# Reordered prologue of a fused two-layer GNN kernel: block normalisation, window tables, first gathered rows, accumulator clearing and edge prefetch across the engines

A Trainium2 kernel in raw Bass, reviewed for correctness before it was run.

## The reference

~~~python
import numpy as np
import jax
import jax.numpy as jnp
def _softmax(x, axis=-1):
    return jax.nn.softmax(x, axis=axis)
def _gelu(x):
    return jax.nn.gelu(x, approximate=True)
def _silu(x):
    return jax.nn.silu(x)
def _sigmoid(x):
    return jax.nn.sigmoid(x)
def _layernorm(x, axis=-1, eps=1e-05):
    m = jnp.mean(x, axis=axis, keepdims=True)
    v = jnp.var(x, axis=axis, keepdims=True)
    return (x - m) / jnp.sqrt(v + eps)
def _scatter_add(tgt, idx, src, axis=0):
    return tgt.at[idx].add(src)
def _segment_sum(src, seg, n):
    return jax.ops.segment_sum(src, seg, n)
kernel_name = 'mk_gnn_preln_d2_gnn_r8_48917a'
def setup_inputs(seed: int=0):
    np.random.seed(seed)
    _w = jnp.asarray
    def _rec_inputs():
        import jax
        import jax.numpy as jnp
        _gk = jax.random.key(seed)
        x = -0.0003713 + 1 * jax.random.normal(jax.random.fold_in(_gk, 1), (12500, 128), jnp.float32)
        src = jax.random.randint(jax.random.fold_in(_gk, 2), (200000,), 0, 12500, jnp.int32)
        dst = jnp.minimum((12500 * jax.random.uniform(jax.random.fold_in(_gk, 3), (200000,)) ** 2.0).astype(jnp.int32), 99999)
        _o = jnp.argsort(dst, stable=True)
        src = src[_o]
        dst = dst[_o]
        edge_attr_64 = -8.16379e-05 + 0.999858 * jax.random.normal(jax.random.fold_in(_gk, 12), (200000, 64), jnp.float32)
        edge_weight = jax.random.uniform(jax.random.fold_in(_gk, 14), (200000,), jnp.float32, 0.0, 0.999999)
        return (x, src, dst, edge_attr_64, edge_weight)
    x, src, dst, edge_attr_64, edge_weight = _rec_inputs()
    def _L0_gnn_setup():
        import jax, jax.numpy as jnp
        import numpy as np
        N_NODES = 12500
        N_EDGES = 200000
        IN_FEATS = 128
        OUT_FEATS = 128
        EDGE_HIDDEN = 64
        key = jax.random.key(seed)
        ks = jax.random.split(key, 7)
        h = jax.random.normal(ks[0], (N_NODES, IN_FEATS), dtype=jnp.float32)
        edge_feat = jax.random.normal(ks[1], (N_EDGES, EDGE_HIDDEN), dtype=jnp.float32)
        src = jax.random.randint(ks[2], (N_EDGES,), 0, N_NODES)
        dst = jax.random.randint(ks[3], (N_EDGES,), 0, N_NODES)
        stdv = 1.0 / np.sqrt(OUT_FEATS)
        stdv_e = 1.0 / np.sqrt(IN_FEATS)
        weight = jax.random.uniform(ks[4], (IN_FEATS, OUT_FEATS), minval=-stdv, maxval=stdv, dtype=jnp.float32)
        weight_edge = jax.random.uniform(ks[5], (EDGE_HIDDEN, IN_FEATS), minval=-stdv_e, maxval=stdv_e, dtype=jnp.float32)
        bias = jax.random.uniform(ks[6], (OUT_FEATS,), minval=-stdv, maxval=stdv, dtype=jnp.float32)
        return {'h': h, 'edge_feat': edge_feat, 'src': src, 'dst': dst, 'num_nodes': N_NODES, 'weight': weight, 'weight_edge': weight_edge, 'bias': bias}
    _L0_gnn_all = _L0_gnn_setup()
    _L0_gnn_in = {k: v for k, v in _L0_gnn_all.items() if k in ('weight', 'weight_edge', 'bias')}
    del _L0_gnn_all
    def _L1_gnn_setup():
        import jax, jax.numpy as jnp
        import numpy as np
        N = 12500
        E = 200000
        IN_CH = 128
        OUT_CH = 128
        def gcn_conv(x, edge_index, edge_weight, W, b):
            n = x.shape[0]
            loop_idx = jnp.arange(n, dtype=edge_index.dtype)
            row = jnp.concatenate([edge_index[0], loop_idx])
            col = jnp.concatenate([edge_index[1], loop_idx])
            w = jnp.concatenate([edge_weight, jnp.ones((n,), dtype=edge_weight.dtype)])
            deg = jax.ops.segment_sum(w, col, num_segments=n)
            dinv = jnp.where(deg > 0, jax.lax.rsqrt(deg), 0.0)
            norm = dinv[row] * w * dinv[col]
            xw = x @ W
            msgs = xw[row] * norm[:, None]
            out = jax.ops.segment_sum(msgs, col, num_segments=n)
            return out + b
        key = jax.random.key(seed)
        k1, k2, k3, k4, k5 = jax.random.split(key, 5)
        x = jax.random.normal(k1, (N, IN_CH), dtype=jnp.float32)
        edge_index = jax.random.randint(k2, (2, E), 0, N, dtype=jnp.int64)
        edge_weight = jax.random.uniform(k3, (E,), dtype=jnp.float32)
        W = jax.random.normal(k4, (IN_CH, OUT_CH), dtype=jnp.float32) / np.float32(np.sqrt(IN_CH))
        b = jnp.zeros((OUT_CH,), dtype=jnp.float32)
        return {'x': x, 'edge_index': edge_index, 'edge_weight': edge_weight, 'W': W, 'b': b}
    _L1_gnn_all = _L1_gnn_setup()
    _L1_gnn_in = {k: v for k, v in _L1_gnn_all.items() if k in ('W', 'b')}
    del _L1_gnn_all
    return {'x': x, 'src': src, 'dst': dst, 'edge_attr_64': edge_attr_64, 'edge_weight': edge_weight, 'L0_gnn_weight': _L0_gnn_in['weight'], 'L0_gnn_weight_edge': _L0_gnn_in['weight_edge'], 'L0_gnn_bias': _L0_gnn_in['bias'], 'L1_gnn_W': _L1_gnn_in['W'], 'L1_gnn_b': _L1_gnn_in['b']}
def reference(x, src, dst, edge_attr_64, edge_weight, L0_gnn_weight, L0_gnn_weight_edge, L0_gnn_bias, L1_gnn_W, L1_gnn_b):
    import jax
    import jax.numpy as jnp
    def _L0_gnn_ref(h, edge_feat, src, dst, num_nodes, weight, weight_edge, bias):
        import jax, jax.numpy as jnp
        import numpy as np
        N_NODES = 12500
        N_EDGES = 200000
        IN_FEATS = 128
        OUT_FEATS = 128
        EDGE_HIDDEN = 64
        eh = edge_feat @ weight_edge
        m = eh + h[src]
        agg = jax.ops.segment_sum(m, dst, num_segments=num_nodes)
        deg = jax.ops.segment_sum(jnp.ones((dst.shape[0],), dtype=h.dtype), dst, num_segments=num_nodes)
        norm = jnp.clip(deg, 1.0, None) ** (-0.5)
        agg = agg * norm[:, None]
        out = agg @ weight + bias
        return jax.nn.relu(out)
    def _L1_gnn_ref(x, edge_index, edge_weight, W, b):
        import jax, jax.numpy as jnp
        import numpy as np
        N = 12500
        E = 200000
        IN_CH = 128
        OUT_CH = 128
        def gcn_conv(x, edge_index, edge_weight, W, b):
            n = x.shape[0]
            loop_idx = jnp.arange(n, dtype=edge_index.dtype)
            row = jnp.concatenate([edge_index[0], loop_idx])
            col = jnp.concatenate([edge_index[1], loop_idx])
            w = jnp.concatenate([edge_weight, jnp.ones((n,), dtype=edge_weight.dtype)])
            deg = jax.ops.segment_sum(w, col, num_segments=n)
            dinv = jnp.where(deg > 0, jax.lax.rsqrt(deg), 0.0)
            norm = dinv[row] * w * dinv[col]
            xw = x @ W
            msgs = xw[row] * norm[:, None]
            out = jax.ops.segment_sum(msgs, col, num_segments=n)
            return out + b
        return jax.nn.relu(gcn_conv(x, edge_index, edge_weight, W, b))
    edge_index = jnp.stack([src, dst])
    h = jnp.maximum(_layernorm(x, axis=-1), 0.0)
    x = x + _L0_gnn_ref(h, edge_attr_64, src, dst, 12500, L0_gnn_weight, L0_gnn_weight_edge, L0_gnn_bias)
    h = jnp.maximum(_layernorm(x, axis=-1), 0.0)
    x = x + _L1_gnn_ref(h, edge_index, edge_weight, L1_gnn_W, L1_gnn_b)
    return x
_drawn_inputs = setup_inputs
def setup_inputs(seed=0):
    import zlib
    import numpy as np
    out = dict(_drawn_inputs(seed))
    spreads = {'L1_gnn_b': (0.0, 0.1)}
    factors = {}
    for name, (base, spread) in spreads.items():
        noise = np.random.default_rng([zlib.crc32(name.encode()), seed]).standard_normal(out[name].shape)
        drawn = base * np.exp(spread * noise) if base else spread * noise
        out[name] = jnp.asarray(drawn.astype(out[name].dtype))
    for name, factor in factors.items():
        out[name] = (out[name] * factor).astype(out[name].dtype)
    return out
~~~

## The kernel before

This version passed the check below.

Parts that the change does not touch are left out, as marked.

~~~python
import concourse.bass as bass
from concourse import mybir
from contextlib import ExitStack
def gnn_two_layers(nc, x, src, dst, edge_attr, edge_w, w0, w0_edge, b0, w1, b1, out, h_tab, g_tab):
    f32 = mybir.dt.float32
    i32 = mybir.dt.int32
    ALU = mybir.AluOpType
    ACT = mybir.ActivationFunctionType
    AX = mybir.AxisListType
    P = 128
    N, D = x.shape
    E = src.shape[0]
    DE = edge_attr.shape[1]
    K = 4
    CH = K * P
    NC = E // CH
    TAIL = E - NC * CH
    TP = TAIL // K
    assert TP * K == TAIL and 0 < TP < P
    NCH = NC + 1
    U = 10
    IT = NC // U
    assert IT * U == NC
    EF = 5
    ES = 2
    HU = U // 2
    DX = DE + 2
    NB = -(-N // P)
    NT = N - (NB - 1) * P
    NP = (NB + 1) * P
    G = 7
    NG = NB // G
    assert NG * G == NB
    G4 = 4
    CUTS = [0, G, 3 * G, 7 * G, 11 * G, NB]
    NBT = len(CUTS) - 1
    ZP = 2
    HT = HU * K
    NM = IT + 1
    PAD = 64
    assert all((t * 147) >> 10 == t // G for t in range(NB + 1))
    RG = NC // P
    RR = NC - RG * P
    EPS = 1e-5
    ctx = ExitStack()
    with ctx:
        def sb(name, shape, dt=f32):
            return ctx.enter_context(nc.sbuf_tensor(name, shape, dt))
        def sem(name):
            return ctx.enter_context(nc.semaphore(name))
        agg = sb("agg", [P, 2, NP])
        xs = sb("xs", [P, NB, D])
        dst_tab = sb("dst_tab", [P, K, NCH])
        w_tab = sb("w_tab", [P, K, NCH])
        ring = sb("ring", [P, U, K * D])
        ef = sb("ef", [P, EF, K * DE])
        es = sb("es", [P, ES, K, DX])
        SS = sb("SS", [P, 3, K, P])
        S = SS[:, 0:2]
        SX = SS[:, 2]
        xrel = sb("xrel", [P, K])
        idx = sb("idx", [P, U, K], i32)
        MW = -(-(U + 1) // 4) * 4
        meta = sb("meta", [1, NM, MW], i32)
        ident = sb("ident", [P, P])
        w0_sb = sb("w0_sb", [P, D])
        w1_sb = sb("w1_sb", [P, D])
        wew = sb("wew", [P, D])
# ... lines 69 to 75 left out
        q = sb("q", [P, 2, G])
        scale = sb("scale", [P, G])
        shift = sb("shift", [P, G])
        dinv = sb("dinv", [P, NB])
        gbuf = SS[:, :, :, :].rearrange("p a k n -> p (a k n)")[:, 0:G * D].rearrange("p (g d) -> p g d", g=G)
        pre = SS[:, :, :, :].rearrange("p a k n -> p (a k n)")
# ... lines 82 to 85 left out
        weT = pre[:, 3 * P:3 * P + DE]
        packed_row = pre[0:1, 512:512 + NCH].bitcast(i32)
        least_row = pre[0:1, 512 + NCH:512 + 2 * NCH]
        least = [pre[0:1, 1296:1296 + NM + PAD], pre[0:1, 1296 + NM + PAD:1296 + 2 * (NM + PAD)]]
        group_i = pre[0:1, 448:448 + NM].bitcast(i32)
        group_s = pre[0:1, 25:25 + NM].bitcast(i32)
        ln = stage[:, :, :, :].rearrange("p g a n -> p (g a n)")
        stats0 = ln[:, 0:6 * NB].rearrange("p (b s) -> p b s", s=6)
        v0, r0, q0, u0, scale0, shift0 = (ln[:, (6 + n) * NB:(7 + n) * NB] for n in range(6))
        lx = ln[:, 12 * NB:12 * NB + 12 * U * K]
        stats_x = lx[:, 0:6 * U * K].rearrange("p (t s) -> p t s", s=6)
        vx, rx, qx, ux, scale_x, shift_x = (lx[:, (6 + n) * U * K:(7 + n) * U * K] for n in range(6))
        RL = 5 * CH
        assert 2 * RL <= NP
        rows_w = agg[:, 1, 0:RL].rearrange("p (g e) -> p g e", g=5)
        rows_d = agg[:, 1, RL:2 * RL].rearrange("p (g e) -> p g e", g=5)
        rows_di = agg[:, 1, RL:2 * RL].bitcast(i32).rearrange("p (g e) -> p g e", g=5)
        hbuf = agg[:, 0, 0:NB * P].rearrange("p (b d) -> p b d", d=D)
        bank = [ctx.enter_context(nc.psum_tensor(f"bank{i}", [P, 512], f32)) for i in range(8)]
        iota = bank[7][:, 0:P]
        win = [bank[0], bank[1]]
        winx = bank[2]
        tr = [bank[3], bank[4]]
        gt = [bank[5], bank[6]]
        ZB = [0, 0, 0, 1, 1, 2, 2]
# ... lines 111 to 115 left out
        degs = bank[6][:, 0:2 * G].rearrange("p (g j) -> p g j", j=2)
        x_in = [sem(f"x_in{g}") for g in range(NBT)]
        rows_zero = sem("rows_zero")
        x_zero = sem("x_zero")
# ... lines 120 to 126 left out
        meta_t = sem("meta_t")
        tab_t = sem("tab_t")
        tab_ok = sem("tab_ok")
        dchain = sem("dchain")
        var_ok = sem("var_ok")
        sqrt_ok = sem("sqrt_ok")
        affine_ok = sem("affine_ok")
        h_ready = sem("h_ready")
        h_out = [sem(f"h_out{g}") for g in range(NBT)]
        agg_zero = sem("agg_zero")
        we_t = sem("we_t")
        we_tc = sem("we_tc")
        wew_t = sem("wew_t")
        wew_ok = sem("wew_ok")
        es_ones = sem("es_ones")
        ef_in = [sem(f"ef_in{i}") for i in range(EF)]
        es_ready = sem("es_ready")
        class Layer:
            def __init__(self, n):
                self.idx_in = [sem(f"idx_in{n}_{h}") for h in range(2)]
                self.opened = sem(f"opened{n}")
                self.got = [sem(f"got{n}_{u}") for u in range(U)]
                self.s_ready = sem(f"s_ready{n}")
                self.win_ready = sem(f"win_ready{n}")
# ... lines 151 to 154 left out
                self.addedx = sem(f"addedx{n}")
        L0, L1 = Layer(0), Layer(1)
        vx_ok = sem("vx_ok")
        sqrt_x_ok = sem("sqrt_x_ok")
        affine_x_ok = sem("affine_x_ok")
        normed = sem("normed")
        stx_ok = sem("stx_ok")
        rows_d_ok = sem("rows_d_ok")
# ... lines 163 to 187 left out
        def batch(a, g):
            return a[:, CUTS[g]:CUTS[g + 1]]
        def half(a, h):
            return a[:, h * HT:(h + 1) * HT]
        def loop(eng, n, body, first=1):
            for i in range(first):
                body(i)
            with eng.Fori(first, n) as i:
                body(i)
        def ge(eng, s, val):
            if not (isinstance(val, int) and val <= 0):
                eng.wait_ge(s, val)
        def load_meta(eng, regs, i):
            eng.load(regs, meta[0:1, bass.ds(i, 1), U + 1 - len(regs):U + 1])
        def node_groups(eng, i, count, grp, work):
            if isinstance(i, int) and i == 0:
                return
            n = eng.snap(count, min_val=0, max_val=NG)
            with eng.If(n > 0):
                with eng.Fori(0, n):
                    work()
                    eng.reg_add(grp, grp, 1)
            with eng.Else():
                pass
        xg = x[0:(NB - 1) * P, :].rearrange("(b p) d -> p b d", p=P)
        og = out[0:(NB - 1) * P, :].rearrange("(b p) d -> p b d", p=P)
        hg = h_tab.rearrange("(b p) d -> p b d", p=P)
        gg = g_tab.rearrange("(b p) d -> p b d", p=P)
        @block.sync
        def _(sp):
            def load_idx(L, i, h, used):
                for u in range(h * HU, (h + 1) * HU):
                    for s, n in used(u):
                        ge(sp, s, n)
                sp.dma_start(idx[:, h * HU:(h + 1) * HU, :],
                             src[bass.ds((i * U + h * HU) * CH, HU * CH)]
                             .rearrange("(u p k) -> p u k", u=HU, k=K)).then_inc(L.idx_in[h], 16)
            def load_idx_tail(L):
                sp.wait_ge(L.got[0], 16 * K * IT)
                sp.dma_start(idx[0:TP, 0, :], src[NC * CH:E].rearrange("(p k) -> p k", k=K)
                             ).then_inc(L.idx_in[0], 16)
            for h in range(2):
                load_idx(L0, 0, h, lambda u: [])
            for g in range(NBT):
                lo, hi = CUTS[g], min(CUTS[g + 1], NB - 1)
                sp.dma_start(xs[:, lo:hi, :], xg[:, lo:hi, :]).then_inc(x_in[g], 16)
            sp.wait_ge(x_zero, 1)
            sp.dma_start(xs[0:NT, NB - 1, :], x[(NB - 1) * P:N, :]).then_inc(x_in[NBT - 1], 16)
            sp.dma_start(w0_sb[:, :], w0).then_inc(consts_in, 16)
            sp.dma_start(w1_sb[:, :], w1).then_inc(consts_in, 16)
            sp.dma_start(we_sb, w0_edge).then_inc(consts_in, 16)
            sp.dma_start(b0_sb[:, :], b0.partition_broadcast(P)).then_inc(consts_in, 16)
            sp.dma_start(b1_sb[:, :], b1.partition_broadcast(P)).then_inc(consts_in, 16)
            for g in range(NBT):
                lo, hi = CUTS[g], CUTS[g + 1]
                sp.wait_ge(h_ready, hi)
                sp.dma_start(hg[:, lo:hi, :], hbuf[:, lo:hi, :]).then_inc(h_out[g], 16)
            def ef_load(c, u):
                ge(sp, es_ready, 2 * (c - EF + 1))
                sp.dma_start(ef[:, u % EF, :], edge_attr[bass.ds(c * CH, CH), :]
                             .rearrange("(p k) d -> p (k d)", k=K)).then_inc(ef_in[u % EF], 16)
            def body0(i):
                for h in range(2):
                    if not isinstance(i, int):
                        load_idx(L0, i, h, lambda u: [(L0.got[u], 16 * K * i)])
                    for u in range(h * HU, (h + 1) * HU):
                        ef_load(i * U + u, u)
            loop(sp, IT, body0)
            load_idx_tail(L0)
            sp.wait_ge(es_ready, 2 * (NC - EF + 1))
            sp.dma_start(ef[0:TP, 0, :], edge_attr[NC * CH:E, :].rearrange("(p k) d -> p (k d)", k=K)
                         ).then_inc(ef_in[0], 16)
            def body1(i):
                for h in range(2):
                    if isinstance(i, int):
                        load_idx(L1, i, h, lambda u: [(L0.got[u], 16 * K * (IT + (u == 0)))])
                    else:
                        load_idx(L1, i, h, lambda u: [(L1.got[u], 16 * K * i)])
            loop(sp, IT, body1)
            load_idx_tail(L1)
        @block.gpsimd
        def _(pool):
            pool.memset(xs[:, NB - 1, :], 0.0).then_inc(x_zero, 1)
            for rows in (rows_di, rows_w):
                pool.memset(rows[:, RG:RG + 2, :], 0).then_inc(rows_zero, 1)
            pool.memset(ident[:, :], 0.0).then_inc(ident_ok, 1)
            pool.wait_ge(ident_ok, 1)
            pool.affine_select(out=ident[:, :], in_=ident[:, :], compare_op=ALU.not_equal, fill=1.0,
                               base=0, pattern=[[-1, P]], channel_multiplier=1).then_inc(ident_ok, 1)
            pool.iota(iota_i, pattern=[[1, P]], base=0, channel_multiplier=0).then_inc(iota_ok, 1)
            pool.memset(es[:, :, :, :], 1.0).then_inc(es_ones, 1)
            pool.memset(wew[:, :], 0.0).then_inc(wew_zero, 1)
            pool.memset(pick[:, :], 0.0).then_inc(pick_ok, 1)
            pool.wait_ge(pick_ok, 1)
            pool.affine_select(out=pick[:, :], in_=pick[:, :], compare_op=ALU.not_equal, fill=1.0,
                               base=-DE, pattern=[[-1, 2]], channel_multiplier=1).then_inc(pick_ok, 1)
            def gathers(L, table, i, u, rows, added):
                c = i * U + u
                if u % HU == 0:
                    pool.wait_ge(L.idx_in[u // HU], 16 * (i + 1))
                ge(pool, L.added, added * (c - U + 1))
                pool.sem_inc(L.opened, 1)
                for k in range(K):
                    pool.indirect_dma_start(
                        ring[0:rows, u, k * D:(k + 1) * D], None, table[:, :],
                        bass.IndirectOffsetOnAxis(ap=idx[0:rows, u, k:k + 1], axis=0),
                    ).then_inc(L.got[u], 16)
            for u in range(U):
                gathers(L0, x, 0, u, P, 2)
            pool.wait_ge(tab_t, 2 * K)
            pool.memset(agg[:, 1, :], 0.0).then_inc(agg_zero, 1)
            for g in range(ZP):
                pool.wait_ge(h_out[g], 16)
                pool.memset(agg[:, 0, CUTS[g] * P:CUTS[g + 1] * P], 0.0).then_inc(agg_zero, 1)
            for L, table, done, first, added in ((L0, h_tab, [(s, 16) for s in h_out[ZP:]], 1, 2),
                                                 (L1, g_tab, [(g_out, 16 * NG)], 0, 1)):
                for s, n in done:
                    pool.wait_ge(s, n)
                def body(i):
                    for u in range(U):
                        gathers(L, table, i, u, P, added)
                if first == 0:
                    body(0)
                with pool.Fori(1, IT) as i:
                    body(i)
                gathers(L, table, IT, 0, TP, added)
        @block.scalar
        def _(act):
            def norm_rows(g):
                act.wait_ge(affine_ok, g + 1)
                for b in range(CUTS[g], CUTS[g + 1]):
                    act.activation(hbuf[:, bass.ds(b, 1), :], xs[:, bass.ds(b, 1), :], ACT.Relu,
                                   bias=shift0[:, bass.ds(b, 1)], scale=scale0[:, bass.ds(b, 1)]
                                   ).then_inc(h_ready, 1)
            def tables(lo, hi):
                for n in range(lo, hi):
                    act.wait_ge(tab_t, n + 1)
                    act.activation((dst_tab, w_tab)[n // K][:, n % K, :], tr[n % 2][:, 0:NCH], ACT.Copy
                                   ).then_inc(tab_ok, 1)
            act.wait_ge(rows_zero, 2)
            for i, (rows, a) in enumerate(((rows_di, dst), (rows_w, edge_w))):
                act.dma_start(rows[:, 0:RG, :], a[0:RG * P * CH].rearrange("(g c e) -> c g e", g=RG, c=P)
                              ).then_inc(rows_in, 16)
                act.dma_start(rows[0:RR, RG, :], a[RG * P * CH:NC * CH].rearrange("(c e) -> c e", c=RR)
                              ).then_inc(rows_in, 16)
                act.dma_start(rows[0:1, RG + 1, 0:TAIL], a[NC * CH:E].rearrange("(c e) -> c e", c=1)
                              ).then_inc(rows_in, 16)
                act.dma_start(rows[0:1, RG + 1, TAIL:CH], a[E - CH + TAIL:E].rearrange("(c e) -> c e", c=1)
                              ).then_inc(rows_in, 16)
            for g in range(NBT):
                act.wait_ge(var_ok, g + 1)
                act.activation(batch(q0, g), batch(v0, g), ACT.Sqrt).then_inc(sqrt_ok, 1)
                if g > 0:
                    norm_rows(g - 1)
            norm_rows(NBT - 1)
            tables(0, 2 * K)
            for h in range(2):
                act.wait_ge(vx_ok, h + 1)
                act.activation(half(qx, h), half(vx, h), ACT.Sqrt).then_inc(sqrt_x_ok, 1)
            for t in range(U * K):
                if t % HT == 0:
                    act.wait_ge(affine_x_ok, t // HT + 1)
                row = ring[:, t // K, t % K * D:(t % K + 1) * D]
                act.activation(row, row, ACT.Relu, bias=shift_x[:, t:t + 1], scale=scale_x[:, t:t + 1]
                               ).then_inc(normed, 1)
            act.wait_ge(we_t, 1)
            act.activation(weT, gt[0][:, 0:DE], ACT.Copy).then_inc(we_tc, 1)
            act.wait_ge(wew_t, 1)
            act.wait_ge(wew_zero, 1)
            act.activation(wew[0:DE, :], gt[1][0:DE, 0:D], ACT.Copy).then_inc(wew_ok, 1)
            def edge_cols(i, u):
                c = i * U + u
                ge(act, L0.added, 2 * (c - ES + 1))
                act.wait_ge(ef_in[u % EF], 16 * (i * (U // EF) + u // EF + 1))
                act.activation(es[:, u % ES, :, 0:DE], ef[:, u % EF, :].rearrange("p (k d) -> p k d", k=K),
                               ACT.Copy).then_inc(es_ready, 1)
                act.activation(es[:, u % ES, :, DE + 1:DX], w_tab[:, :, bass.ds(c, 1)], ACT.Copy
                               ).then_inc(es_ready, 1)
            def tail_cols():
                act.wait_ge(L0.added, 2 * (NC - ES + 1))
                act.wait_ge(ef_in[0], 16 * (IT * (U // EF) + 1))
                act.activation(es[0:TP, 0, :, 0:DE], ef[0:TP, 0, :].rearrange("p (k d) -> p k d", k=K),
                               ACT.Copy).then_inc(es_ready, 1)
                act.activation(es[0:TP, 0, :, DE + 1:DX], w_tab[0:TP, :, NC:NC + 1], ACT.Copy
                               ).then_inc(es_ready, 1)
            grp = act.alloc_register("act_group")
            count = act.alloc_register("act_final_groups")
            def node_group0(added):
                g = act.snap(grp, min_val=0, max_val=NG - 1)
                act.wait_ge(L0.added, added)
                for j in range(G):
                    act.activation(stage[:, j, :, :], agg[:, :, bass.ds((g * G + j) * P, P)], ACT.Copy
                                   ).then_inc(staged, 1)
                for n in range(2):
                    act.wait_ge(gvar_ok, g * 2 + (n + 1))
                    w = 2 - n
                    act.activation(q[:, 0:w, :], v[:, 0:w, :], ACT.Sqrt).then_inc(gsqrt_ok, 1)
                act.wait_ge(gaffine_ok, g + 1)
                for j in range(G):
                    act.activation(gbuf[:, j:j + 1, :], xs[:, bass.ds(g * G + j, 1), :], ACT.Relu,
                                   bias=shift[:, j:j + 1], scale=scale[:, j:j + 1]).then_inc(g_ready, 1)
                act.wait_ge(g_ready, (g + 1) * G)
                act.dma_start(gg[:, bass.ds(g * G, G), :], gbuf[:, :, :]).then_inc(g_out, 16)
            def node_group1(added):
                g = act.snap(grp, min_val=0, max_val=NG - 1)
                act.wait_ge(L1.added, added)
                for j in range(G):
                    act.activation(stage[:, j, 0, :], agg[:, 0, bass.ds((g * G + j) * P, P)], ACT.Copy
                                   ).then_inc(staged1, 1)
                with act.If(g < NG - 1):
                    g = act.snap(grp, min_val=0, max_val=NG - 2)
                    act.wait_ge(out_ok, (g + 1) * G)
                    act.dma_start(og[:, bass.ds(g * G, G), :], xs[:, bass.ds(g * G, G), :]).then_inc(out_done, 16)
                with act.Else():
                    act.wait_ge(out_ok, NB)
                    act.dma_start(og[:, NB - G:NB - 1, :], xs[:, NB - G:NB - 1, :]).then_inc(out_done, 16)
                    act.dma_start(out[(NB - 1) * P:N, :], xs[0:NT, NB - 1, :]).then_inc(out_done, 16)
            act.wait_ge(tab_ok, 2 * K)
            act.wait_ge(es_ones, 1)
            for L, adds, node_group in ((L0, 2, node_group0), (L1, 1, node_group1)):
                act.reg_mov(grp, 0)
                def body(i):
                    if L is L0:
                        for u in range(U):
                            edge_cols(i, u)
                    load_meta(act, [count], i)
                    node_groups(act, i, count, grp, lambda: node_group(adds * U * (i + 1)))
                if L is L0:
                    act.wait_ge(final_ok, 1)
                loop(act, IT, body)
                if L is L0:
                    tail_cols()
                load_meta(act, [count], IT)
                node_groups(act, IT, count, grp, lambda: node_group(adds * NCH))
            act.wait_ge(out_done, (NG + 1) * 16)
        @block.vector
        def _(dve):
# ... lines 425 to 437 left out
            def rsqrt(lk, vv, rr, qq):
# ... lines 439 to 442 left out
                lk(nc.vector.tensor_tensor(rr, rr, qq, ALU.mult))
            def windows():
                dve.wait_ge(rows_in, 8 * 16)
                link(nc.vector.tensor_copy(rows_d, rows_di))
# ... lines 447 to 458 left out
            def least_dst():
                dve.wait_ge(meta_t, 1)
                link(nc.vector.tensor_copy(packed_row, gt[0][0:1, 0:NCH]))
                link(nc.vector.tensor_scalar(least_row.bitcast(i32), packed_row, 7, None, ALU.arith_shift_right))
                nc.vector.memset(meta[:, :, :], 0)
                nc.vector.memset(least[0], float(NB * P))
                link(nc.vector.memset(least[1], float(NB * P)))
                nc.vector.tensor_copy(meta[:, 0:IT, 0:U], packed_row[:, 0:NC].rearrange("o (i u) -> o i u", u=U))
                nc.vector.tensor_copy(meta[:, IT, 0:1], packed_row[:, NC:NCH])
                nc.vector.tensor_reduce(least[0][:, 0:IT - 1], least_row.bitcast(i32)[:, U:NC]
                                        .rearrange("o (i u) -> o i u", u=U), AX.X, ALU.min)
                link(nc.vector.tensor_copy(least[0][:, IT - 1:IT], least_row.bitcast(i32)[:, NC:NCH]))
                n, reach = 0, 1
                while reach < NM:
# ... lines 473 to 476 left out
                link(nc.vector.tensor_scalar(group_s, group_i, 7, None, ALU.arith_shift_right))
                link(nc.vector.tensor_scalar(group_i, group_s, 147.0, None, ALU.mult))
                link(nc.vector.tensor_scalar(group_s, group_i, 10, None, ALU.arith_shift_right))
                link(nc.vector.tensor_copy(meta[:, 0:2, U], group_s[:, 0:2]))
                nc.vector.tensor_tensor(meta[:, 2:NM, U], group_s[:, 2:NM], group_s[:, 1:NM - 1], ALU.subtract
                                        ).then_inc(final_ok, 1)
            def affine0(g):
                dve.wait_ge(sqrt_ok, g + 1)
                rr = batch(r0, g)
                rsqrt(link, batch(v0, g), rr, batch(q0, g))
                nc.vector.tensor_copy(batch(scale0, g), rr)
                nc.vector.scalar_tensor_tensor(out=batch(shift0, g), in0=batch(u0, g), scalar=-0.5, in1=rr,
                                               op0=ALU.mult, op1=ALU.mult).then_inc(affine_ok, 1)
            def ring_norm(h):
                for t in range(h * HT, (h + 1) * HT):
                    if t % K == 0:
                        dve.wait_ge(L0.got[t // K], 16 * K)
                    nc.vector.bn_stats(stats_x[:, t, :], ring[:, t // K, t % K * D:(t % K + 1) * D]
                                       ).then_inc(stx_ok, 1)
                dve.wait_ge(stx_ok, (h + 1) * HT)
                variance(link, stats_x[:, h * HT:(h + 1) * HT, :], half(vx, h), half(ux, h), half(rx, h),
                         half(shift_x, h)).then_inc(vx_ok, 1)
            def ring_affine(h):
                dve.wait_ge(sqrt_x_ok, h + 1)
                rsqrt(link, half(vx, h), half(rx, h), half(qx, h))
                nc.vector.tensor_copy(half(scale_x, h), half(rx, h))
                nc.vector.scalar_tensor_tensor(out=half(shift_x, h), in0=half(ux, h), scalar=-0.5,
                                               in1=half(rx, h), op0=ALU.mult, op1=ALU.mult
                                               ).then_inc(affine_x_ok, 1)
            for g in range(NBT):
                dve.wait_ge(x_in[g], 16 if g < NBT - 1 else 32)
                for b in range(CUTS[g], CUTS[g + 1]):
                    dve.bn_stats(stats0[:, bass.ds(b, 1), :].rearrange("p o s -> p (o s)"),
                                 xs[:, bass.ds(b, 1), :].rearrange("p o d -> p (o d)")).then_inc(st_ok, 1)
                if g > 0:
                    affine0(g - 1)
                dve.wait_ge(st_ok, CUTS[g + 1])
                variance(link, stats0[:, CUTS[g]:CUTS[g + 1], :], batch(v0, g), batch(u0, g), batch(r0, g),
                         batch(shift0, g)).then_inc(var_ok, 1)
            affine0(NBT - 1)
            windows()
            ring_norm(0)
            least_dst()
            ring_norm(1)
            ring_affine(0)
            nc.vector.memset(agg[:, 0, NB * P:NP], 0.0).then_inc(agg_zero, 1)
            for g in range(ZP, NBT - 1):
                dve.wait_ge(h_out[g], 16)
                nc.vector.memset(agg[:, 0, CUTS[g] * P:CUTS[g + 1] * P], 0.0).then_inc(agg_zero, 1)
            ring_affine(1)
            dve.wait_ge(h_out[NBT - 1], 16)
            nc.vector.memset(agg[:, 0, CUTS[NBT - 1] * P:NB * P], 0.0).then_inc(agg_zero, 1)
            extras = dve.alloc_register("extras_seen")
            writes = dve.alloc_register("xrel_writes")
            start = dve.alloc_register("window_start")
            startx = dve.alloc_register("extra_window_start")
            def one_hot(L, dest, rel):
                for k in range(K):
                    d, w = rel(k)
                    if L is L0:
                        last = nc.vector.tensor_scalar(dest[:, k, :], iota, d, None, ALU.is_equal)
                    else:
                        last = nc.vector.tensor_scalar(dest[:, k, :], iota, d, w, ALU.is_equal, ALU.mult)
                return last
            def add_window(L, at, ps, s):
                ops = [(D, 0)] if L is L1 else [(D, 0), (DX, 1)]
                for rows, plane in ops:
                    w = agg[0:rows, plane, bass.ds(at, P)]
                    nc.vector.tensor_tensor(w, w, ps[0:rows, plane * P:(plane + 1) * P], ALU.add).then_inc(s, 1)
            def build(L, c, u):
                ge(dve, L.win_ready, c - 1)
                col = bass.ds(c, 1)
                one_hot(L, S[:, u % 2], lambda k: (dst_tab[:, k, col], w_tab[:, k, col])).then_inc(L.s_ready, 1)
            def finish(L, c, u, packed_c):
                adds = 2 if L is L0 else 1
                n = packed_c & (P - 1)
                dve.reg_mov(start, packed_c >> 7)
                at = dve.snap(start, min_val=0, max_val=N - 1)
                ge(dve, L.added, adds * c)
                col = bass.ds(c, 1)
                with dve.If(n > 0):
                    nc.vector.tensor_copy(xrel[:, :], dst_tab[:, :, col].rearrange("p k o -> p (k o)")
                                          ).then_inc(L.xrel_ok, 1)
                    dve.reg_add(writes, writes, 1)
                    dve.reg_mov(startx, start)
                    with dve.Fori(0, n):
                        dve.wait_ge(L.xrel_ok, dve.snap(writes, min_val=1))
                        nc.vector.tensor_scalar(xrel[:, :], xrel[:, :], float(-P), None, ALU.add
# ... lines 565 to 568 left out
                        dve.wait_ge(L.xrel_ok, dve.snap(writes, min_val=1))
                        one_hot(L, SX, lambda k: (xrel[:, k:k + 1], w_tab[:, k, col])).then_inc(L.sx_ready, 1)
                        dve.wait_ge(L.winx_ready, dve.snap(extras, min_val=1))
                        add_window(L, dve.snap(startx, min_val=0, max_val=N - 1), winx, L.addedx)
                with dve.Else():
                    pass
                dve.wait_ge(L.win_ready, c + 1)
                add_window(L, at, win[u % 2], L.added)
            LINKS = 16
            def node_group0():
# ... lines 579 to 587 left out
                nc.vector.tensor_scalar(v[:, 1, :], r[:, 1, :], 1e-30, None, ALU.max).then_inc(gvar_ok, 1)
                glink(nc.vector.tensor_scalar(scale[:, :], r[:, 1, :], 0.0, None, ALU.is_gt))
                dve.wait_ge(gsqrt_ok, g * 2 + 1)
                rsqrt(glink, v[:, :, :], r[:, :, :], q[:, :, :])
                glink(nc.vector.tensor_tensor(dinv[:, bass.ds(g * G, G)], r[:, 1, :], scale[:, :], ALU.mult))
                for j in range(G + 2):
                    if j - 2 >= 0:
# ... lines 595 to 611 left out
                rsqrt(glink, v[:, 0, :], r[:, 0, :], q[:, 0, :])
                glink(nc.vector.tensor_tensor(scale[:, :], r[:, 0, :], dinv[:, bass.ds(g * G, G)], ALU.mult))
                nc.vector.scalar_tensor_tensor(out=shift[:, :], in0=r[:, 1, :], scalar=-0.5, in1=scale[:, :],
                                               op0=ALU.mult, op1=ALU.mult).then_inc(gaffine_ok, 1)
                for n, w in ((0, G4), (1, G - G4)):
                    dve.wait_ge(g_t, g * G + (n * G4 + w))
                    nc.vector.tensor_copy(agg[:, 0, bass.ds((g * G + n * G4) * P, w * P)], gt[n][:, 0:w * P]
                                          ).then_inc(seeded, 1)
                assert steps[0] == LINKS, steps[0]
# ... lines 621 to 640 left out
            def edge_loop(L, node_group):
# ... lines 642 to 644 left out
                def body(i):
# ... lines 646 to 651 left out
                    node_groups(dve, i, words[U], grp, node_group)
                loop(dve, IT, body)
                load_meta(dve, words, IT)
                build(L, NC, 0)
                finish(L, NC, 0, dve.snap(words[0], min_val=0, max_val=N * P))
                node_groups(dve, IT, words[U], grp, node_group)
            dve.wait_ge(consts_in, 5 * 16)
            dve.wait_ge(final_ok, 1)
            dve.wait_ge(tab_ok, 2 * K)
            dve.wait_ge(wew_ok, 1)
            dve.wait_ge(iota_ps, 1)
            dve.wait_ge(agg_zero, NBT + 2)
            edge_loop(L0, node_group0)
            dve.wait_ge(seeded, 2 * NG)
            edge_loop(L1, node_group1)
        @block.tensor
        def _(pe):
# ... lines 669 to 673 left out
            for g, n in groups:
                last = nc.tensor.transpose(gt[0][0:1, place[g]:place[g] + n], packed[0:n, g:g + 1],
                                           ident[0:n, 0:n])
            last.then_inc(meta_t, 1)
            for n in range(2 * K):
                rows, k = (rows_d, rows_w)[n // K], n % K
                ge(pe, tab_ok, n - 1)
                if n == 0:
                    pe.wait_ge(rows_d_ok, 5)
                for g, m in groups:
                    last = nc.tensor.transpose(tr[n % 2][:, place[g]:place[g] + m],
                                               rows[0:m, g, :].rearrange("c (p k) -> c k p", k=K)[:, k, :],
                                               ident[0:m, 0:m])
                last.then_inc(tab_t, 1)
            pe.wait_ge(consts_in, 5 * 16)
            pe.wait_ge(final_ok, 1)
# ... lines 690 to 693 left out
            def sums(L, ps, slot, ti, tiles, rows, s):
                for k in range(K):
                    last = mm(ps[:, 0:P], ring[0:rows, slot, k * D:(k + 1) * D], tiles[0:rows, k, :],
                              start=(k == 0), stop=(k == K - 1))
                if L is L0:
                    for k in range(K):
                        last = mm(ps[0:DX, P:2 * P], es[0:rows, ti, k, :], tiles[0:rows, k, :],
                                  start=(k == 0), stop=(k == K - 1))
                last.then_inc(s, 1)
            def chunk(L, c, u, rows, fills, val):
                n = val & (P - 1)
                if L is L0 and isinstance(c, int) and c < U:
                    pe.wait_ge(normed, K * (c + 1))
                else:
                    pe.wait_ge(L.got[u], 16 * K * fills)
                if L is L0:
                    pe.wait_ge(es_ready, 2 * (c + 1))
                pe.wait_ge(L.s_ready, c + 1)
                ge(pe, L.added, (2 if L is L0 else 1) * (c - 1))
                sums(L, win[u % 2], u, u % ES, S[:, u % 2], rows, L.win_ready)
                with pe.If(n > 0):
# ... lines 715 to 722 left out
            def node_group0():
                g = pe.snap(grp, min_val=0, max_val=NG - 1)
                for j in range(G):
                    pe.wait_ge(staged, g * G + (j + 1))
                    last = mm(degs[:, j, :], stage[:, j, 1, :], pick[:, :], start=True, stop=True)
                last.then_inc(deg_t, 1)
                for j in range(G):
                    mm(z(j), stage[:, j, 0, :], w0_sb[:, :], start=True, stop=False)
# ... lines 731 to 756 left out
_INS = ["x", "src", "dst", "edge_attr_64", "edge_weight", "L0_gnn_weight", "L0_gnn_weight_edge", "L0_gnn_bias",
        "L1_gnn_W", "L1_gnn_b"]
def kernel(**inputs):
# ... lines 760 to 765 left out
    for name in _INS:
        a = _np.ascontiguousarray(inputs[name])
        arrays[f"in_{name}"] = a
        args.append(nc.dram_tensor(f"in_{name}", a.shape, _mybir.dt.from_np(a.dtype), kind="ExternalInput").ap())
    n, d = inputs["x"].shape
    args.append(nc.dram_tensor("out_x", (n, d), _mybir.dt.float32, kind="ExternalOutput").ap())
    padded = -(-n // 128) * 128
    for name in ("h_table", "g_table"):
        args.append(nc.dram_tensor(name, (padded, d), _mybir.dt.float32).ap())
# ... lines 775 to 778 left out
~~~

## The change

The change shortens the start-up before the first edge loop. Vector computes the destination windows before the last batch of row statistics, so Tensor can begin the table transposes sooner. Scalar interleaves the last batch's normalisation with the table evacuations, two blocks per table, and prepares the edge weight before normalising the first gathered rows. Vector releases the first half of those rows before it works on the second half, and Sync prefetches the second trip's indices ahead of most edge-feature loads.

~~~diff
--- before.py
+++ after.py
@@ -34,8 +34,9 @@
     G4 = 4
     CUTS = [0, G, 3 * G, 7 * G, 11 * G, NB]
     NBT = len(CUTS) - 1
     ZP = 2
+    LB = 2
     HT = HU * K
     NM = IT + 1
     PAD = 64
     assert all((t * 147) >> 10 == t // G for t in range(NB + 1))
@@ -245,15 +246,19 @@
             def ef_load(c, u):
                 ge(sp, es_ready, 2 * (c - EF + 1))
                 sp.dma_start(ef[:, u % EF, :], edge_attr[bass.ds(c * CH, CH), :]
                              .rearrange("(p k) d -> p (k d)", k=K)).then_inc(ef_in[u % EF], 16)
-            def body0(i):
+            for u in range(EF):
+                ef_load(u, u)
+            for h in range(2):
+                load_idx(L0, 1, h, lambda u: [(L0.got[u], 16 * K)])
+            for c in range(EF, 2 * U):
+                ef_load(c, c % U)
+            with sp.Fori(2, IT) as i:
                 for h in range(2):
-                    if not isinstance(i, int):
-                        load_idx(L0, i, h, lambda u: [(L0.got[u], 16 * K * i)])
+                    load_idx(L0, i, h, lambda u: [(L0.got[u], 16 * K * i)])
                     for u in range(h * HU, (h + 1) * HU):
                         ef_load(i * U + u, u)
-            loop(sp, IT, body0)
             load_idx_tail(L0)
             sp.wait_ge(es_ready, 2 * (NC - EF + 1))
             sp.dma_start(ef[0:TP, 0, :], edge_attr[NC * CH:E, :].rearrange("(p k) d -> p (k d)", k=K)
                          ).then_inc(ef_in[0], 16)
@@ -312,19 +317,18 @@
                     body(i)
                 gathers(L, table, IT, 0, TP, added)
         @block.scalar
         def _(act):
-            def norm_rows(g):
+            def norm_rows(g, blocks):
                 act.wait_ge(affine_ok, g + 1)
-                for b in range(CUTS[g], CUTS[g + 1]):
+                for b in blocks:
                     act.activation(hbuf[:, bass.ds(b, 1), :], xs[:, bass.ds(b, 1), :], ACT.Relu,
                                    bias=shift0[:, bass.ds(b, 1)], scale=scale0[:, bass.ds(b, 1)]
                                    ).then_inc(h_ready, 1)
-            def tables(lo, hi):
-                for n in range(lo, hi):
-                    act.wait_ge(tab_t, n + 1)
-                    act.activation((dst_tab, w_tab)[n // K][:, n % K, :], tr[n % 2][:, 0:NCH], ACT.Copy
-                                   ).then_inc(tab_ok, 1)
+            def table(n):
+                act.wait_ge(tab_t, n + 1)
+                act.activation((dst_tab, w_tab)[n // K][:, n % K, :], tr[n % 2][:, 0:NCH], ACT.Copy
+                               ).then_inc(tab_ok, 1)
             act.wait_ge(rows_zero, 2)
             for i, (rows, a) in enumerate(((rows_di, dst), (rows_w, edge_w))):
                 act.dma_start(rows[:, 0:RG, :], a[0:RG * P * CH].rearrange("(g c e) -> c g e", g=RG, c=P)
                               ).then_inc(rows_in, 16)
@@ -337,25 +341,30 @@
             for g in range(NBT):
                 act.wait_ge(var_ok, g + 1)
                 act.activation(batch(q0, g), batch(v0, g), ACT.Sqrt).then_inc(sqrt_ok, 1)
                 if g > 0:
-                    norm_rows(g - 1)
-            norm_rows(NBT - 1)
-            tables(0, 2 * K)
-            for h in range(2):
-                act.wait_ge(vx_ok, h + 1)
-                act.activation(half(qx, h), half(vx, h), ACT.Sqrt).then_inc(sqrt_x_ok, 1)
-            for t in range(U * K):
-                if t % HT == 0:
-                    act.wait_ge(affine_x_ok, t // HT + 1)
-                row = ring[:, t // K, t % K * D:(t % K + 1) * D]
-                act.activation(row, row, ACT.Relu, bias=shift_x[:, t:t + 1], scale=scale_x[:, t:t + 1]
-                               ).then_inc(normed, 1)
+                    norm_rows(g - 1, range(CUTS[g - 1], CUTS[g]))
+            act.wait_ge(vx_ok, 1)
+            act.activation(half(qx, 0), half(vx, 0), ACT.Sqrt).then_inc(sqrt_x_ok, 1)
+            for n in range(2 * K):
+                last = range(CUTS[NBT - 1], NB)
+                norm_rows(NBT - 1, last[n * LB:(n + 1) * LB])
+                table(n)
+            norm_rows(NBT - 1, last[2 * K * LB:])
             act.wait_ge(we_t, 1)
             act.activation(weT, gt[0][:, 0:DE], ACT.Copy).then_inc(we_tc, 1)
             act.wait_ge(wew_t, 1)
             act.wait_ge(wew_zero, 1)
             act.activation(wew[0:DE, :], gt[1][0:DE, 0:D], ACT.Copy).then_inc(wew_ok, 1)
+            for t in range(U * K):
+                if t % HT == 0:
+                    act.wait_ge(affine_x_ok, t // HT + 1)
+                if t == K:
+                    act.wait_ge(vx_ok, 2)
+                    act.activation(half(qx, 1), half(vx, 1), ACT.Sqrt).then_inc(sqrt_x_ok, 1)
+                row = ring[:, t // K, t % K * D:(t % K + 1) * D]
+                act.activation(row, row, ACT.Relu, bias=shift_x[:, t:t + 1], scale=scale_x[:, t:t + 1]
+                               ).then_inc(normed, 1)
             def edge_cols(i, u):
                 c = i * U + u
                 ge(act, L0.added, 2 * (c - ES + 1))
                 act.wait_ge(ef_in[u % EF], 16 * (i * (U // EF) + u // EF + 1))
@@ -503,8 +512,10 @@
                 nc.vector.scalar_tensor_tensor(out=half(shift_x, h), in0=half(ux, h), scalar=-0.5,
                                                in1=half(rx, h), op0=ALU.mult, op1=ALU.mult
                                                ).then_inc(affine_x_ok, 1)
             for g in range(NBT):
+                if g == NBT - 1:
+                    windows()
                 dve.wait_ge(x_in[g], 16 if g < NBT - 1 else 32)
                 for b in range(CUTS[g], CUTS[g + 1]):
                     dve.bn_stats(stats0[:, bass.ds(b, 1), :].rearrange("p o s -> p (o s)"),
                                  xs[:, bass.ds(b, 1), :].rearrange("p o d -> p (o d)")).then_inc(st_ok, 1)
@@ -513,20 +524,21 @@
                 dve.wait_ge(st_ok, CUTS[g + 1])
                 variance(link, stats0[:, CUTS[g]:CUTS[g + 1], :], batch(v0, g), batch(u0, g), batch(r0, g),
                          batch(shift0, g)).then_inc(var_ok, 1)
             affine0(NBT - 1)
-            windows()
+            def zero_batch(g):
+                dve.wait_ge(h_out[g], 16)
+                nc.vector.memset(agg[:, 0, CUTS[g] * P:CUTS[g + 1] * P], 0.0).then_inc(agg_zero, 1)
             ring_norm(0)
             least_dst()
+            nc.vector.memset(agg[:, 0, NB * P:NP], 0.0).then_inc(agg_zero, 1)
+            ring_affine(0)
+            for g in range(ZP, NBT - 2):
+                zero_batch(g)
             ring_norm(1)
-            ring_affine(0)
-            nc.vector.memset(agg[:, 0, NB * P:NP], 0.0).then_inc(agg_zero, 1)
-            for g in range(ZP, NBT - 1):
-                dve.wait_ge(h_out[g], 16)
-                nc.vector.memset(agg[:, 0, CUTS[g] * P:CUTS[g + 1] * P], 0.0).then_inc(agg_zero, 1)
+            zero_batch(NBT - 2)
             ring_affine(1)
-            dve.wait_ge(h_out[NBT - 1], 16)
-            nc.vector.memset(agg[:, 0, CUTS[NBT - 1] * P:NB * P], 0.0).then_inc(agg_zero, 1)
+            zero_batch(NBT - 1)
             extras = dve.alloc_register("extras_seen")
             writes = dve.alloc_register("xrel_writes")
             start = dve.alloc_register("window_start")
             startx = dve.alloc_register("extra_window_start")
~~~

## The check

The check is the build for the chip, then a run in the instruction-level simulator with its race detector on. The run must end, and the outputs must be finite and agree with the reference within bounds. The ways it can end:

A. it passes
B. a data race: two accesses to the same memory (SBUF, PSUM or DRAM) that nothing orders, a PSUM bank conflict among them
C. a semaphore race: a wait that different increments can meet, or an increment or clear that is not ordered with a wait and can change what the wait sees
D. deadlock or hang: instructions wait on each other for ever, whether the build finds the cycle, the simulator stops, or the run times out
E. NaN or inf turns up in an output or on the way
F. wrong values: finite, but they differ from the reference by more than the check allows
G. a read of memory that was never written or still holds another tile's data, or an access out of bounds
H. the build refuses the kernel: no space, an operand or instruction that the hardware rules do not allow, or a check of the builder such as low-precision accumulation
I. the chip stops the program with an error

## The review, before the run

The arithmetic is untouched. The risks are waiting cycles, counts, and buffers that now overlap in time.

**Cycles between Scalar and Vector.** This is the riskiest part.
- Vector's `windows()` at `g == NBT - 1` waits for `rows_in` 128. Scalar issues those eight DMAs before its first `var_ok` wait, needing only `rows_zero` from GpSimd.
- `affine0(3)` waits for `sqrt_ok` 4. Scalar gives it after `var_ok` 4, which precedes `windows()`.
- Scalar's `act.wait_ge(vx_ok, 1)` needs `affine0(4)` and `ring_norm(0)`. These need `sqrt_ok` 5, already given, and the start-up gathers. The gathers need only the first index loads.
- `table(n)` needs `tab_t`, so Tensor must have `rows_d_ok` 5 from `windows()`, which is done by then.
- `we_t` needs `final_ok` from `least_dst()`, which needs only Tensor's `meta_t`.
- At `t == K` Scalar waits for `vx_ok` 2. Vector reaches it after `ring_affine(0)` (`sqrt_x_ok` 1, given before the tables), `zero_batch(2)` (`h_ready` 49) and `ring_norm(1)`.
- `ring_affine(1)` then gets `sqrt_x_ok` 2. `zero_batch(4)` needs `h_ready` 98, which Scalar reached before the edge weight. No cycle closes.

**Counts.**
- The last batch is blocks 77 to 97, so 21 blocks. Eight tables times `LB` = 2 gives 16, and `last[2 * K * LB:]` gives 5. `h_ready` still ends at 98.
- `agg_zero` gets 1 + 2 from GpSimd. Vector adds one for the pad and one each for batches 2, 3 and 4. The total is 7 = `NBT + 2`.
- `tab_ok` is 8, `normed` 40, `vx_ok`, `sqrt_x_ok` and `affine_x_ok` 2 each.

**Sync's prefetch.**
- Chunks 0 to 4 load without a wait. The trip-1 index loads wait for `got[u]` 64, which all four start-up gathers of that slot must supply, so no gather still reads `idx`.
- Trip-1 gathers still wait for `idx_in` 32 and `L0.added`.
- Chunks 5 to 19 use slot `c % U % EF`, equal to `c % 5`, and wait for `es_ready` 2 to 30, so the previous occupant has been copied out. `Fori(2, IT)` continues at chunk 20 without omission or repeat.

**Row ring and its statistics.**
- Scalar may now normalise slot 0 while `ring_norm(1)` reads slots 5 to 9. These are disjoint.
- It does not touch slot 1 before `vx_ok` 2. Slots 5 to 9 wait for `affine_x_ok` 2.
- Vector's writes to the second halves of `shift_x` and `rx` are columns 20 to 39. Scalar then reads columns 0 to 3.

**Accumulator planes.**
- `hbuf` is plane 0. Each clear waits for that batch's `h_out[g]`, and that DMA waits for Scalar through `h_ready`.
- The pad starts at column 12544, beyond the last block.
- `rows_d` and `rows_w` are in plane 1. GpSimd clears it only after `tab_t` 8.

**PSUM.** The PSUM page says different engines may not share a bank and quadrant at once. Tensor alternates `tr[n % 2]` under `ge(pe, tab_ok, n - 1)`. `gt[0]` is rewritten only after `final_ok`, hence after `least_dst()` read it. The edge weight's `we_t`, `we_tc`, `wew_t` handshake keeps its order.

**Vector's own chains.** The VectorE page warns that adjacent dependent instructions need a semaphore. The moved functions carry their `link` calls with them. The new neighbours touch different columns or tensors. `windows()` does not consume the last statistics batch.

**Least trust.** The body of `windows()` is partly left out. If its scratch shared the live `stats0`, `v0` or `shift0` columns in `stage`, running it earlier would corrupt them. The visible layout speaks against that: `group_s` starts at column 25 of `pre`, leaving room for five arrays of `RG + 2` = 5 columns, and the row data is in plane 1. An unseen wait there is the other residual risk, but its visible wait is satisfied early.

Bounds, dtypes and initialisation are unchanged; new integer slices stay inside `src` and `edge_attr`.

Chances: A 91%, B 3%, C 1%, D 2%, E 0.5%, F 1%, G 0.5%, H 0.5%, I 0.5%.

Forecast: A

## The result

The version passed the check.

## Which parts matter

Each of these was run through the same check:

- the change without its part at lines 507 to 528 (from `dve.wait_ge(x_in[g], 16 if g < NBT - 1 else 32)`) of the kernel before: passed the check

## Why

The change moves start-up work around on Vector, Scalar and Sync. It holds because each moved step still waits for what it consumes, and no new wait closes a ring.

**Second-half square root.** Scalar takes half 0 early with `act.wait_ge(vx_ok, 1)`, before the tables. Half 1 sits inside the row loop under `if t == K:`. With `K` = 4 and `HT` = 20, that is after four rows and before `affine_x_ok` is awaited at 2.
- At t = 0 Scalar waits for `affine_x_ok` 1. Vector gives it in `ring_affine(0)`, whose `dve.wait_ge(sqrt_x_ok, h + 1)` was met earlier.
- Vector then runs `zero_batch(2)` and `ring_norm(1)`, which release `vx_ok` 2.
- Placing both square roots at `t == K` would hang (not run). Scalar would stop at t = 0 on `affine_x_ok` 1. Vector would stop in `ring_affine(0)` on `sqrt_x_ok` 1, whose increment stands later in Scalar's code.
- Placing half 1 at `t == HT`, in the same position after the affine wait, would hang the same way one count higher (not run).

**Normalising while statistics still run.** Scalar may rewrite ring slot 0 while Vector's `ring_norm(1)` reads slots 5 to 9. Besides its statistics, the second `variance` call, whose body is not printed, is handed only `half(vx, h)`, `half(ux, h)`, `half(rx, h)` and `half(shift_x, h)`, columns 20 to 39. Scalar is then reading columns 0 to 3 of `shift_x` and `scale_x`. Passing `half(shift_x, 0)` there as scratch could have raced with Scalar (not run).

**Last batch between tables.** The batch is blocks 77 to 97. The slices `last[n * LB:(n + 1) * LB]` give 16 blocks and `last[2 * K * LB:]` gives 5, so `h_ready` ends at 98. Python slices clamp, so any `LB` of 0 or more would still cover each block once. Table n waits for `tab_t` n + 1, and Tensor waits for `tab_ok` before it rewrites a `tr` bank. Longer gaps between tables delay Tensor but do not unorder it.

**Clearing the accumulator.** Each `zero_batch(g)` waits for `h_out[g]`. Batches 2, 3 and 4 need `h_ready` 49, 77 and 98, all of which Scalar reaches before the edge weight. GpSimd adds three to `agg_zero` and Vector adds four, which meets `NBT + 2` = 7.

**Index and edge prefetch.** The second trip's indices wait for `16 * K` = 64 on each `got[u]`, which all four start-up gathers of that slot must supply. Those gathers read the input `x`, and their `L.added` bound is 0 or less, which `ge` skips, so they do not wait for the edge loop. Dropping that wait could have overwritten `idx` under live gathers (not run). Chunks 5 to 19 wait for `es_ready` 2 to 30, and `sp.Fori(2, IT)` resumes at chunk 20. No `idx_in` or `ef_in` semaphore has two loads in flight.

**Early `windows()`.** It waits for `rows_in` 128, from loads that Scalar issues before its first `var_ok` wait. Its row data lies in plane 1 of `agg`, while `hbuf` is plane 0.

The run without the Vector part kept `windows()` after `affine0(NBT - 1)` and both `ring_norm` calls before `ring_affine(0)`. It passed. The new Scalar and Sync orders therefore hold with either Vector order, and correctness does not depend on the Vector move.

That run does not settle whether the Vector move holds with the old Scalar order (not run). Part of `windows()` and the definitions of the `link` and `variance` helpers are not printed, so their safety in the new place rests on the pass. Nothing shown tells whether the change is faster.

## On a chip

A pass in the simulator says nothing of real durations, and nothing shown gives a chip timing for the new order. The Trainium skill's page "DMA: Bandwidth & Descriptors" says that only the full count of 16 means that data has landed, and that two transfers in flight on one semaphore can satisfy a wait early. The printed waits on `idx_in`, `ef_in`, `got` and `rows_in` ask for full totals or allow one load at a time, so the printed code leaves no such opening on these semaphores, but no chip run is shown.

## The review in hindsight

The review forecast A, and it passed. The step that decided it was following the waits between Scalar and Vector in code order. It noted that `sqrt_x_ok` 1 is given before the tables, that `vx_ok` 2 is awaited only after `ring_affine(0)` is free to run, and that `zero_batch(4)` needs an `h_ready` which Scalar reaches before the edge weight.

The counts also bore weight: 16 + 5 blocks, 3 + 4 on `agg_zero`, and chunk 20 as the point where Sync's loop resumes. The check that Vector writes columns 20 to 39 while Scalar reads columns 0 to 3 closed the new overlap in time.

Its least trusted place was `windows()`, whose body is partly left out. The inference from `group_s` starting at column 25 is plausible, but printed lines cannot prove it. The review could have added that the half-1 square root must come before the wait for `affine_x_ok` 2, since that bound is part of what makes `t == K` a safe place.

## What to carry to other kernels

When work is reordered across engines, write each engine's waits and increments in code order and check that each increment stands before any wait that indirectly needs it. When a two-half step becomes staggered, check that the second half's scratch is sliced by half as well as its results. When a prefetch is pulled ahead, recount the slot's release value and the first index of the remaining loop. A run with one part of a reorder put back shows, as far as the check can see, whether the other parts rely on it.
